# A change to a kernel

A Trainium2 kernel in raw Bass. Each change is traced through the code before it is run; then its result is given, and at the end why.

## The inputs

From the reference program:

~~~python
kernel_name = 'mk_adaln_d1_jaxref_r4_0bc225'
~~~

The reference program's inputs, by name, type and shape:

~~~text
L0_attn_x: float32 [8, 2048, 256]
L0_attn_w_qkv: float32 [256, 1536]
L0_attn_b_qkv: float32 [1536]
L0_attn_w_fc: float32 [512, 256]
L0_attn_b_fc: float32 [256]
L0_attn_gamma: float32 [256]
L0_attn_beta: float32 [256]
L0_ffn_W_r: float32 [256, 256]
L0_ffn_W_k: float32 [256, 256]
L0_ffn_W_v: float32 [256, 256]
L0_ffn_mu_r: float32 [256]
L0_ffn_mu_k: float32 [256]
L0_c: float32 [8, 256]
L0_wmod: float32 [256, 1536]
~~~

## The kernel

This version passes the check below. Parts that the changes do not touch are left out, as marked.

~~~python
from contextlib import ExitStack
import concourse.bass as bass
from concourse import mybir
F32 = mybir.dt.float32
F32R = mybir.dt.float32r
ALU = mybir.AluOpType
ACT = mybir.ActivationFunctionType
AX = mybir.AxisListType.X
P = 128
def adaln_block(nc, x, w_qkv, b_qkv, w_fc, b_fc, gamma, beta, w_r, w_k, w_v, mu_r, mu_k, c, wmod, out):
    B, L, D = x.shape
    HD = w_fc.shape[0]
    DX = 64
    H = HD // DX
    KD = D // P
    NP = H // 2
    CT = 512
    CH = L // CT
    NT = CT // P
    LAST = D - 1
    QK = 2 * HD
    SM_SCALE = float(DX) ** -0.5
    EPS_LN, EPS_ATT = 1e-5, 1e-6
# ... lines 24 to 26 left out
    with ExitStack() as ctx:
        def sb(name, shape):
            return ctx.enter_context(nc.sbuf_tensor(name, shape, F32))
        def part(name, shape):
            return ctx.enter_context(nc.sbuf_tensor(name, shape, F32R))
        def bank(name):
            return ctx.enter_context(nc.psum_tensor(name, [P, 512], F32))
        def sem(name):
            return ctx.enter_context(nc.semaphore(name))
# ... lines 36 to 60 left out
        scratch = nc.dram_tensor("row_scratch", [B, 5 * D + QK], F32)
        rows = sb("rows", [P, 4, D])
# ... lines 63 to 90 left out
        x2 = sb("x2", [P, CH, NT, D])
# ... lines 92 to 106 left out
        NR = 5 * D + QK
        CB, CA, QB, GB = 0, D, 2 * D, 2 * D + QK
# ... lines 109 to 141 left out
        row8_stored = sem("row8_stored")
        gates_loaded = sem("gates_loaded")
        ca_loaded = sem("ca_loaded")
        edge_loaded = sem("edge_loaded")
        now_ready = sem("now_ready")
        now_step = sem("now_step")
        prep_step = sem("prep_step")
# ... lines 149 to 175 left out
        att_done = sem("att_done")
# ... lines 177 to 180 left out
        x2_ready = sem("x2_ready")
# ... lines 182 to 195 left out
        k_done = sem("k_done")
# ... lines 197 to 203 left out
        ro_ready = sem("ro_ready")
        y_ready = sem("y_ready")
        y_stored = [sem(f"y_stored{s}") for s in range(2)]
        def wait_past(eng, semaphore, count):
            if not isinstance(count, int) or count > 0:
                eng.wait_ge(semaphore, count)
        block = ctx.enter_context(nc.Block())
        @block.sync
        def _(sp):
            def load_x(b, j):
                sp.dma_start(x_in[:, j], x_v[b, j]).then_inc(x_loaded[j], 16)
            def load_ca(b):
                src = scratch[b, CA:CA + D].partition_broadcast(P)
                sp.dma_start(rows[:, 3], src).then_inc(ca_loaded, 16)
                sp.dma_start(wqk_aug[P - 1:P, KD - 1, :], scratch[b, QB:QB + QK].unsqueeze(0)).then_inc(edge_loaded, 16)
                sp.dma_start(res[P - 1:P, KD - 1, :], scratch[b, CB:CB + D].unsqueeze(0)).then_inc(edge_loaded, 16)
            def load_gates(b):
                src = scratch[b, GB:GB + 3 * D].partition_broadcast(P)
                sp.dma_start(rows[:, 0:3].rearrange("p r d -> p (r d)"), src).then_inc(gates_loaded, 16)
            def next_x(b, j):
                sp.wait_ge(z_ready, CH * (b - 1) + j + 1)
                sp.wait_ge(xb_ready, CH * (b - 1) + j + 1)
                load_x(b, j)
            def next_ca(b):
                sp.wait_ge(m_ready, b)
                sp.wait_ge(wv_ready, b)
                load_ca(b)
            def next_gates(b):
                sp.wait_ge(xb_ready, CH * b)
                sp.wait_ge(now_ready, b)
                load_gates(b)
            def store_y(b, j):
                sp.wait_ge(y_ready, CH * b + j + 1)
                sp.dma_start(out_v[b, j], y[:, j % 2]).then_inc(y_stored[j % 2], 16)
            def row_steps(b):
                next_ca(b + 1)
                next_gates(b + 1)
                next_x(b + 2, 0)
                next_x(b + 2, 1)
                next_x(b + 2, 2)
                store_y(b, 0)
                next_x(b + 2, 3)
                for j in range(1, CH):
                    store_y(b, j)
            wmod_v = wmod.rearrange("(k p) n -> p k n", p=P)
            sp.dma_start(c_sb, c).then_inc(c_loaded, 16)
            load_x(0, 0)
            sp.dma_start(wmod_sb[:, :, 0:2 * D], wmod_v[:, :, 0:2 * D]).then_inc(wmod_a_loaded, 16)
            load_x(0, 1)
            load_x(0, 2)
            sp.dma_start(wmod_sb[:, :, 2 * D:6 * D], wmod_v[:, :, 2 * D:6 * D]).then_inc(wmod_b_loaded, 16)
            load_x(0, 3)
            for n, w in enumerate((w_r, w_k, w_v)):
                sp.dma_start(w_ffn[:, n], w.rearrange("(k p) n -> p k n", p=P)).then_inc(ffn_loaded, 16)
            sp.wait_ge(row8_a_ready, 1)
            sp.dma_start(scratch[:, 0:GB], row8[:, 0:GB]).then_inc(row8_stored, 16)
            sp.wait_ge(row8_stored, 16)
            load_ca(0)
            sp.wait_ge(row8_b_ready, 1)
            sp.dma_start(scratch[:, GB:NR], row8[:, GB:NR]).then_inc(row8_stored, 16)
            sp.wait_ge(row8_stored, 32)
            load_gates(0)
            for j in range(CH):
                next_x(1, j)
            row_steps(0)
            with sp.Fori(1, B - 2) as b:
                row_steps(b)
            next_ca(B - 1)
            next_gates(B - 1)
            for b in (B - 2, B - 1):
                for j in range(CH):
                    store_y(b, j)
            for s in range(2):
                sp.wait_ge(y_stored[s], 16 * B * CH // 2)
        @block.gpsimd
        def _(pool):
# ... lines 280 to 313 left out
            def rstd_a(b, j):
                layernorm_factors(CH * b + j, st_a[:, j], ag_a[:, j], st_a_done, ag_a_step, rs_a_ready, EPS_LN)
            def rstd_2(b, j):
                i, ag = CH * b + j, ag_2[:, j % 2]
                layernorm_factors(i, st_2[:, j % 2], ag, st_2_done, ag_2_step, rs_2_step, EPS_LN)
                nc.gpsimd.tensor_tensor(ag[:, 0], ag[:, 3], minus_one[:], ALU.mult).then_inc(rs_2_step, 1)
                pool.wait_ge(rs_2_step, 2 * i + 2)
                nc.gpsimd.tensor_tensor(ag[:, 1], ag[:, 0], ag[:, 7], ALU.mult).then_inc(rs_2_ready, 1)
            def rstd_o(b, j):
                i, s = CH * b + j, j % 2
                pool.wait_ge(ssq_ready, i + 1)
                nc.gpsimd.tensor_tensor(ve_o[:, s], ssq[:, s], eps_att[:], ALU.add).then_inc(ve_o_done, 1)
                pool.wait_ge(ve_o_done, i + 1)
                nc.gpsimd.tensor_tensor(rs_o[:, s], ve_o[:, s], neg_half[:], ALU.pow).then_inc(rs_o_ready, 1)
            def make_xb(b, j, first=False):
                pool.wait_ge(x_loaded[j], 16 * (b + 1))
                pool.wait_ge(gates_loaded, 16 * (b + 1))
                if not first:
                    pool.wait_ge(x2_ready, CH * (b - 1) + j + 1)
                nc.gpsimd.tensor_tensor(xb[:, j], x_in[:, j], rows[:, 1].unsqueeze(1).to_broadcast([P, NT, D]),
                                        ALU.add).then_inc(xb_ready, 1)
            def prep_wv(b):
                pool.wait_ge(ca_loaded, 16 * (b + 1))
                wait_past(pool, m_ready, b)
                nc.gpsimd.tensor_tensor(wv_aug[:], wv_t[:], rows[:, 3].unsqueeze(1).to_broadcast([P, NP, D]),
                                        ALU.mult).then_inc(wv_step, 1)
                pool.wait_ge(wv_step, 2 * b + 1)
                nc.gpsimd.tensor_tensor(wv_aug[:, :, 0:LAST], wv_aug[:, :, 0:LAST],
                                        wv_aug[:, :, LAST:D].to_broadcast([P, NP, LAST]), ALU.subtract).then_inc(wv_step, 1)
                pool.wait_ge(wv_step, 2 * b + 2)
                nc.gpsimd.tensor_copy(wv_aug[:, :, LAST], vb_col[:, :, b]).then_inc(wv_ready, 1)
            def low_xk(b, j):
                i = CH * b + j
                pool.wait_ge(xk_hi_ready, i + 1)
                nc.gpsimd.tensor_tensor(xk_lo[:], xk, xk_hi[:].bitcast(F32), ALU.subtract).then_inc(xk_lo_ready, 1)
            def add_y(b, j):
                i, s = CH * b + j, j % 2
                pool.wait_ge(ro_ready, 2 * i + 2)
                nc.gpsimd.tensor_tensor(y[:, s], y[:, s], x2[:, j], ALU.add).then_inc(y_ready, 1)
            def row_steps(b, near, far):
                n = b + 1
                rstd_o(b, 0)
                rstd_2(b, 0)
                rstd_o(b, 1)
                if near:
                    make_xb(n, 0)
                rstd_2(b, 1)
                rstd_o(b, 2)
                low_xk(b, 0)
                if near:
                    make_xb(n, 1)
                rstd_2(b, 2)
                if near:
                    make_xb(n, 2)
                rstd_o(b, 3)
                low_xk(b, 1)
                add_y(b, 0)
                rstd_2(b, 3)
                if near:
                    make_xb(n, 3)
                if far:
                    rstd_a(n + 1, 0)
                    rstd_a(n + 1, 1)
                low_xk(b, 2)
                if near:
                    prep_wv(n)
                add_y(b, 1)
                if far:
                    rstd_a(n + 1, 2)
                    rstd_a(n + 1, 3)
                low_xk(b, 3)
                add_y(b, 2)
                add_y(b, 3)
            build_constants()
            for j in range(CH):
                rstd_a(0, j)
# ... lines 390 to 393 left out
                make_xb(0, j, first=True)
            for j in range(CH):
                rstd_a(1, j)
            row_steps(0, True, True)
            with pool.Fori(1, B - 2) as b:
                row_steps(b, True, True)
            row_steps(B - 2, True, False)
            row_steps(B - 1, False, False)
        @block.scalar
        def _(act):
            def load_weights():
                act.dma_start(wqkv_sb[:], w_qkv.rearrange("(k p) n -> p k n", p=P)).then_inc(wqkv_loaded, 16)
                act.dma_start(bqk8, b_qkv[0:QK].partition_broadcast(B)).then_inc(bias_loaded, 16)
                act.dma_start(bfc8, b_fc.partition_broadcast(B)).then_inc(bias_loaded, 16)
            def load_more():
                with nc.allow_non_contiguous_dma(reason="three short vectors onto partitions"):
                    act.dma_start(bv_col[:], b_qkv[QK:3 * HD].rearrange("(n p) -> p n", p=P)).then_inc(small_loaded, 16)
                    act.dma_start(mu_col[:, 0], mu_r.rearrange("(k p) -> p k", p=P)).then_inc(small_loaded, 16)
                    act.dma_start(mu_col[:, 1], mu_k.rearrange("(k p) -> p k", p=P)).then_inc(small_loaded, 16)
                act.dma_start(wqk_last[:], w_qkv[LAST, 0:QK].partition_broadcast(P)).then_inc(small_loaded, 16)
                act.dma_start(gamma8, gamma.partition_broadcast(B)).then_inc(small_loaded, 16)
                act.dma_start(beta8, beta.partition_broadcast(B)).then_inc(small_loaded, 16)
                act.dma_start(wfc_c[:], w_fc.rearrange("(n p) d -> p n d", p=P)).then_inc(wfc_loaded, 16)
            def tanh_c():
                act.wait_ge(c_turned, 1)
                nc.scalar.activation(th_c[:], work[0][:, 0:KD * B], ACT.Tanh, scale=0.5).then_inc(c_tanh, 1)
            def copy_weights(first, dsts):
                for n, (dst, src) in enumerate(dsts):
                    act.wait_ge(w_turned, first + n + 1)
                    nc.scalar.activation(dst.rearrange("p a d -> p (a d)"), src[:], ACT.Copy).then_inc(w_copied, 1)
            def copy_z_t(b, j):
                i = CH * b + j
                for h in range(KD):
                    act.wait_ge(z_turned, 2 * i + h + 1)
                    nc.scalar.activation(z_t[:, j, h], tr[h][:], ACT.Copy).then_inc(z_t_ready, 1)
            def copy_gram(b):
                act.wait_ge(z_used, CH * (b + 1))
                nc.scalar.activation(g_sb[:, 0], gram[:, 0:D], ACT.Copy)
                nc.scalar.activation(g_sb[:, 1, P:D], gram[:, D:D + P], ACT.Copy).then_inc(g_up_ready, 1)
            def copy_gram_low(b):
                act.wait_ge(gram_turned, b + 1)
                nc.scalar.activation(g_sb[:, 1, 0:P], gram[:, D + P:2 * D], ACT.Copy).then_inc(g_ready, 1)
            def copy_gq(b):
                for m in range(KD):
                    act.wait_ge(gq_done, 2 * b + m + 1)
                    nc.scalar.activation(gq[:, m], att[m][:], ACT.Copy).then_inc(gq_ready, 1)
            def exps(b):
                act.wait_ge(s_dif_ready, b + 1)
                nc.scalar.activation(s_exp[:], s_dif[:], ACT.Exp, scale=SM_SCALE).then_inc(exp_done, 1)
            def copy_pv(b):
                for g in range(2):
                    act.wait_ge(pv_done, 2 * b + g + 1)
                    nc.scalar.activation(pv_t[:, 2 * g:2 * g + 2].rearrange("p n d -> p (n d)"), att[g][:],
                                         ACT.Copy).then_inc(pv_ready, 1)
            def squares(b, j):
                i, s = CH * b + j, j % 2
                for t in range(NT):
                    if t % 2 == 0:
                        act.wait_ge(att_done, 2 * i + t // 2 + 1)
                    sq = nc.scalar.activation(x2[:, j, t], att[t // 2][:, (t % 2) * D:(t % 2 + 1) * D], ACT.Square,
                                              scale=float(D) ** -0.5, accum_out=ssq[:, s, t:t + 1])
                sq.then_inc(ssq_ready, 1)
            def copy_h2(b, j):
                i = CH * b + j
                for h in range(KD):
                    act.wait_ge(z2_turned, 2 * i + h + 1)
                    nc.scalar.activation(h2t[:, h, 1 + j * CT:1 + (j + 1) * CT], tr[h][:], ACT.Identity,
                                         bias=mod_now[:, h:h + 1], scale=mod_now[:, 2 + h:3 + h]).then_inc(h2_ready, 1)
            def split_x(b, j):
                i = CH * b + j
                act.wait_ge(xr_mixed, i + 1)
                nc.scalar.activation(xr_hi[:], xr[:], ACT.Copy).then_inc(xr_hi_ready, 1)
                act.wait_ge(xk_mixed, i + 1)
                nc.scalar.activation(xk_hi[:], xk, ACT.Copy).then_inc(xk_hi_ready, 1)
            def take_r(b, j):
                i, s = CH * b + j, j % 2
                wait_past(act, y_stored[s], 16 * (2 * b + j // 2))
                for q in range(2):
                    act.wait_ge(r_done, 2 * i + q + 1)
                    nc.scalar.activation(y[:, s, 2 * q:2 * q + 2].rearrange("p t d -> p (t d)"), work[2 - 2 * q][:],
                                         ACT.Tanh, scale=0.5).then_inc(th_ready, 1)
            def take_k(b, j):
                i = CH * b + j
                for h in range(KD):
                    act.wait_ge(k_done, 2 * i + h + 1)
                    nc.scalar.activation(work[1 + h][:], work[1 + h][:], ACT.Relu).then_inc(k_pos_ready, 1)
                    act.wait_ge(k_pos_ready, 2 * i + h + 1)
                    nc.scalar.activation(work[1 + h][:], work[1 + h][:], ACT.Square).then_inc(k_sq_ready, 1)
                    act.wait_ge(k_sq_ready, 2 * i + h + 1)
                    nc.scalar.activation(k_hi[:, h], work[1 + h][:], ACT.Copy).then_inc(k_hi_ready, 1)
            def prep_base_qk(b):
# ... lines 485 to 489 left out
                ins.then_inc(prep_base, 1)
            def make_z2(b, j):
                i, s = CH * b + j, j % 2
                act.wait_ge(rs_2_ready, i + 1)
                for t in range(NT):
                    ins = nc.scalar.activation(z2[:, t], x2[:, j, t], ACT.Identity, bias=ag_2[:, s, 1, t:t + 1],
                                               scale=ag_2[:, s, 7, t:t + 1])
                ins.then_inc(z2_ready, 1)
            def row_steps(b, near):
                n = b + 1
                squares(b, 0)
                if near:
                    copy_z_t(n, 0)
                    prep_base_qk(n)
                squares(b, 1)
                if near:
                    copy_z_t(n, 1)
                make_z2(b, 0)
                copy_h2(b, 0)
                squares(b, 2)
                if near:
                    copy_z_t(n, 2)
                split_x(b, 0)
                make_z2(b, 1)
                take_r(b, 0)
                take_k(b, 0)
                copy_h2(b, 1)
                squares(b, 3)
                split_x(b, 1)
                if near:
                    copy_z_t(n, 3)
                    copy_gram(n)
                make_z2(b, 2)
                take_r(b, 1)
                if near:
                    copy_gram_low(n)
                take_k(b, 1)
                copy_h2(b, 2)
                if near:
                    copy_gq(n)
                split_x(b, 2)
                make_z2(b, 3)
                take_r(b, 2)
                take_k(b, 2)
                copy_h2(b, 3)
                if near:
                    exps(n)
                    copy_pv(n)
                split_x(b, 3)
                take_r(b, 3)
                take_k(b, 3)
            load_weights()
            tanh_c()
            load_more()
# ... lines 544 to 552 left out
            exps(0)
            copy_weights(2, [(w_rk_hi[:, 0], work[0]), (w_rk_hi[:, 1], work[1]), (w_v_t[:], work[2])])
            copy_pv(0)
            row_steps(0, True)
            with act.Fori(1, B - 1) as b:
                row_steps(b, True)
            row_steps(B - 1, False)
        @block.vector
        def _(dve):
            def make_silu():
                dve.wait_ge(c_tanh, 1)
                nc.vector.scalar_tensor_tensor(silu_u[:], th_c[:], 1.0, work[0][:, 0:KD * B], ALU.add,
                                               ALU.mult).then_inc(row8_step, 1)
                dve.wait_ge(row8_step, 1)
                nc.vector.tensor_scalar(silu[:], silu_u[:], 0.5, None, ALU.mult).then_inc(silu_ready, 1)
# ... lines 568 to 621 left out
            def stats_a(b, j):
                i = CH * b + j
                dve.wait_ge(x_loaded[j], 16 * (b + 1))
                for t in range(NT):
                    ins = nc.vector.bn_stats(st_a[:, j, t], x_in[:, j, t])
                ins.then_inc(st_a_done, 1)
            def make_z(b, j, first=False):
                i = CH * b + j
                dve.wait_ge(rs_a_ready, i + 1)
                if not (first and j < 2):
                    dve.wait_ge(z_used, i - 1)
                for t in range(NT):
                    ins = nc.vector.tensor_scalar(z[:, j % 2, t, 0:LAST], x_in[:, j, t, 0:LAST], ag_a[:, j, 3, t:t + 1],
                                                  ag_a[:, j, 7, t:t + 1], ALU.subtract, ALU.mult)
                ins.then_inc(z_ready, 1)
            def make_x2(b, j):
                i, s = CH * b + j, j % 2
                wait_past(dve, xk_mixed, CH * b + max(j - 1, 0))
                dve.wait_ge(rs_o_ready, i + 1)
                for t in range(NT):
                    ins = nc.vector.scalar_tensor_tensor(t_buf[:, t], att[t // 2][:, (t % 2) * D:(t % 2 + 1) * D],
                                                         rs_o[:, s, t:t + 1], g_row[:], ALU.mult, ALU.mult)
                ins.then_inc(t_done, 1)
                dve.wait_ge(t_done, i + 1)
                dve.wait_ge(xb_ready, i + 1)
                nc.vector.tensor_tensor(x2[:, j], t_buf[:], xb[:, j], ALU.add).then_inc(x2_ready, 1)
            def stats_2(b, j):
                i, s = CH * b + j, j % 2
                dve.wait_ge(x2_ready, i + 1)
                for t in range(NT):
                    ins = nc.vector.bn_stats(st_2[:, s, t], x2[:, j, t])
                ins.then_inc(st_2_done, 1)
            def mix(b, j):
                i = CH * b + j
                dve.wait_ge(x2_ready, CH * b + min(j + 2, CH))
                dve.wait_ge(h2_ready, 2 * i + 2)
                prev = h2t[:, :, j * CT:(j + 1) * CT]
                nc.vector.tensor_tensor(dif, h2t[:, :, 1 + j * CT:1 + (j + 1) * CT], prev, ALU.subtract).then_inc(dif_done, 1)
                dve.wait_ge(dif_done, i + 1)
                for n, (dst, ready) in enumerate(((xr, xr_mixed), (xk, xk_mixed))):
                    for h in range(KD):
                        ins = nc.vector.scalar_tensor_tensor(dst[:, h], dif[:, h], mu_col[:, n, h:h + 1], prev[:, h],
                                                             ALU.mult, ALU.add)
                    ins.then_inc(ready, 1)
            def low_xr(b, j):
                i = CH * b + j
                dve.wait_ge(xr_hi_ready, i + 1)
                nc.vector.tensor_tensor(xr_lo[:], xr[:], xr_hi[:].bitcast(F32), ALU.subtract).then_inc(xr_lo_ready, 1)
            def low_k(b, j):
                i = CH * b + j
                for h in range(KD):
                    dve.wait_ge(k_hi_ready, 2 * i + h + 1)
                    nc.vector.tensor_tensor(k_lo[:, h], work[1 + h][:], k_hi[:, h].bitcast(F32), ALU.subtract).then_inc(k_lo_ready, 1)
            def gate_o(b, j):
                i, s = CH * b + j, j % 2
                dve.wait_ge(th_ready, 2 * i + 2)
                for q in range(2):
                    dve.wait_ge(o_done, 2 * i + q + 1)
                    half = y[:, s, 2 * q:2 * q + 2].rearrange("p t d -> p (t d)")
                    nc.vector.scalar_tensor_tensor(half, half, 1.0, work[q][:], ALU.add, ALU.mult).then_inc(ro_ready, 1)
            def take_g(b):
                dve.wait_ge(gates_loaded, 16 * (b + 1))
                nc.vector.tensor_copy(g_row[:], rows[:, 0])
                nc.vector.tensor_copy(mod_now[:], mod_col[:, 4:8, b]).then_inc(now_step, 1)
                dve.wait_ge(now_step, 3 * b + 1)
            def take_wvf(b):
                wait_past(dve, x2_ready, CH * b + 1)
                nc.vector.tensor_tensor(wvf, w_v_t[:], rows[:, 2].unsqueeze(1).to_broadcast([P, KD, D]),
                                        ALU.mult).then_inc(now_step, 1)
                dve.wait_ge(now_step, 3 * b + 2)
                nc.vector.tensor_copy(wvf_hi[:], wvf).then_inc(now_step, 1)
                dve.wait_ge(now_step, 3 * b + 3)
                nc.vector.tensor_tensor(wvf_lo[:], wvf, wvf_hi[:].bitcast(F32), ALU.subtract).then_inc(now_ready, 1)
                dve.wait_ge(now_ready, b + 1)
            def prep_now(b):
                dve.wait_ge(ca_loaded, 16 * (b + 1))
                nc.vector.tensor_scalar(neg_d[:], rows[:, 3, LAST:D], -1.0, None, ALU.mult).then_inc(prep_step, 1)
                nc.vector.tensor_copy(d_now[:], mod_col[:, 2:4, b]).then_inc(prep_step, 1)
            def prep_qk(b):
                dve.wait_ge(prep_base, b + 1)
                for k in range(KD):
                    n = P if k < KD - 1 else P - 1
                    nc.vector.scalar_tensor_tensor(wqk_aug[0:n, k], wqkv_sb[0:n, k, 0:QK], d_now[0:n, k:k + 1],
                                                   wqk_aug[0:n, k], ALU.mult, ALU.add)
                    ins = nc.vector.scalar_tensor_tensor(res[0:n, k], last_c[0:n], neg_d[0:n], res[0:n, k],
                                                         ALU.mult, ALU.add)
                ins.then_inc(qk_ready, 1)
# ... lines 709 to 714 left out
            def softmax_dif(b):
                dve.wait_ge(score_done, b + 1)
                for g in range(2):
                    lo = g * DX
                    block = gram[lo:lo + DX, :].rearrange("p (n e) -> p n e", n=NP)[:, :, lo:lo + DX]
                    nc.vector.tensor_reduce(s_max[lo:lo + DX], block, AX, ALU.max).then_inc(sm_step, 1)
                dve.wait_ge(sm_step, 4 * b + 2)
                for g in range(2):
                    lo = g * DX
                    block = gram[lo:lo + DX, :].rearrange("p (n e) -> p n e", n=NP)[:, :, lo:lo + DX]
                    ins = nc.vector.tensor_tensor(s_dif[lo:lo + DX], block,
                                                  s_max[lo:lo + DX].unsqueeze(2).to_broadcast([DX, NP, DX]), ALU.subtract)
                ins.then_inc(s_dif_ready, 1)
            def softmax_norm(b):
                dve.wait_ge(exp_done, b + 1)
                nc.vector.tensor_reduce(s_sum[:], s_exp[:], AX, ALU.add).then_inc(sm_step, 1)
                dve.wait_ge(sm_step, 4 * b + 3)
                nc.vector.reciprocal(s_inv[:], s_sum[:]).then_inc(sm_step, 1)
                dve.wait_ge(sm_step, 4 * b + 4)
                for g in range(2):
                    lo = g * DX
                    ins = nc.vector.tensor_tensor(attn[lo:lo + DX, :, lo:lo + DX], s_exp[lo:lo + DX],
                                                  s_inv[lo:lo + DX].unsqueeze(2).to_broadcast([DX, NP, DX]), ALU.mult)
                ins.then_inc(attn_ready, 1)
            def make_m(b):
                dve.wait_ge(m_done, b + 1)
                dve.wait_ge(edge_loaded, 32 * (b + 1))
                nc.vector.tensor_tensor(m_sb[:].rearrange("p k d -> p (k d)"), gram[:],
                                        res[:].rearrange("p k d -> p (k d)"), ALU.add).then_inc(m_ready, 1)
            def row_steps(b, near, far):
                n = b + 1
                take_g(b)
                if near:
                    prep_now(n)
                make_x2(b, 0)
                stats_2(b, 0)
                take_wvf(b)
                if near:
                    make_z(n, 2)
                    prep_qk(n)
                make_x2(b, 1)
                mix(b, 0)
                stats_2(b, 1)
                low_xr(b, 0)
                make_x2(b, 2)
                stats_2(b, 2)
                low_k(b, 0)
                if near:
                    make_z(n, 3)
                mix(b, 1)
                low_xr(b, 1)
                make_x2(b, 3)
                gate_o(b, 0)
                stats_2(b, 3)
                low_k(b, 1)
                mix(b, 2)
                if far:
                    stats_a(n + 1, 0)
                low_xr(b, 2)
                if far:
                    stats_a(n + 1, 1)
                gate_o(b, 1)
                if far:
                    make_z(n + 1, 0)
                    make_z(n + 1, 1)
                low_k(b, 2)
                if near:
                    softmax_dif(n)
                    softmax_norm(n)
                mix(b, 3)
                if far:
                    stats_a(n + 1, 2)
                low_xr(b, 3)
                gate_o(b, 2)
                if far:
                    stats_a(n + 1, 3)
                if near:
                    make_m(n)
                low_k(b, 3)
                gate_o(b, 3)
            make_silu()
            stats_a(0, 0)
            take_mod_col(0, mod_a_done)
# ... lines 798 to 822 left out
            make_m(0)
            dve.wait_ge(mod_col_ready, 2)
            dve.wait_ge(w_copied, 5)
            row_steps(0, True, True)
            with dve.Fori(1, B - 2) as b:
                row_steps(b, True, True)
            row_steps(B - 2, True, False)
            row_steps(B - 1, False, False)
        @block.tensor
        def _(pe):
            mm = nc.tensor.matmul
# ... lines 834 to 838 left out
            def turn_c():
                pe.wait_ge(ident_ready, 1)
                pe.wait_ge(c_loaded, 16)
                for k in range(KD):
                    ins = nc.tensor.transpose(work[0][:, k * B:(k + 1) * B], c_sb[:, k * P:(k + 1) * P], ident[0:B, 0:B])
                ins.then_inc(c_turned, 1)
# ... lines 845 to 897 left out
            def turn_and_gram(b, j, first=False):
                i = CH * b + j
                pe.wait_ge(z_ready, i + 1)
                if first or j == 1:
                    wait_past(pe, z_t_ready, 2 * i)
                elif j == 0:
                    wait_past(pe, h2_ready, 2 * CH * (b - 1))
                else:
                    pe.wait_ge(h2_ready, 2 * (CH * (b - 1) + j - 1))
                for h in range(KD):
                    for t in range(NT):
                        ins = nc.tensor.transpose(tr[h][:, t * P:(t + 1) * P], z[:, j % 2, t, h * P:(h + 1) * P], ident[:])
                    ins.then_inc(z_turned, 1)
                if j == 0 and not first:
                    pe.wait_ge(m_ready, b)
                for t in range(NT):
                    for k in range(KD):
                        ins = mm(gram[:, k * D:(k + 1) * D - k * P], z[:, j % 2, t, k * P:(k + 1) * P], z[:, j % 2, t, k * P:D],
                                 start=(j == 0 and t == 0 and k == 0), stop=(j == CH - 1 and t == NT - 1),
                                 skip_group_check=True)
                ins.then_inc(z_used, 1)
            def attention(b, j):
                i = CH * b + j
                pe.wait_ge(m_ready, b + 1)
                pe.wait_ge(z_t_ready, 2 * i + 2)
                wait_past(pe, t_done, i)
                for q in range(2):
                    for t in (2 * q, 2 * q + 1):
                        for k in range(KD):
                            ins = mm(att[q][:, (t % 2) * D:(t % 2 + 1) * D], z_t[:, j, k, t * P:(t + 1) * P], m_sb[:, k],
                                     start=(k == 0), stop=(k == KD - 1))
                    ins.then_inc(att_done, 1)
            def turn_z2(b, j, last):
                i = CH * b + j
                pe.wait_ge(z2_ready, i + 1)
                if not last and j < CH - 1:
                    pe.wait_ge(z_t_ready, 2 * (i + 1 + CH) + 2)
                else:
                    wait_past(pe, h2_ready, 2 * i)
                for h in range(KD):
                    for t in range(NT):
                        ins = nc.tensor.transpose(tr[h][:, t * P:(t + 1) * P], z2[:, t, h * P:(h + 1) * P], ident[:])
                    ins.then_inc(z2_turned, 1)
            def ffn_r(b, j):
                i = CH * b + j
                pe.wait_ge(xr_lo_ready, i + 1)
                for q in range(2):
                    if q == 1:
                        wait_past(pe, ro_ready, 2 * i - 1)
                    for t in (2 * q, 2 * q + 1):
                        tile = slice(t * P, (t + 1) * P)
                        for ch in range(KD):
                            ins = mm3(work[2 - 2 * q][:, (t % 2) * D:(t % 2 + 1) * D],
                                      (xr_hi[:, ch, tile], xr_lo[:, ch, tile], w_rk_hi[:, 0, ch], w_rk_lo[:, 0, ch]),
                                      start=(ch == 0), stop=(ch == KD - 1))
                    ins.then_inc(r_done, 1)
            def ffn_k(b, j):
                i = CH * b + j
                pe.wait_ge(xk_lo_ready, i + 1)
                for dh in range(KD):
                    if dh == 0:
                        wait_past(pe, ro_ready, 2 * i)
                    else:
                        pe.wait_ge(th_ready, 2 * i + 1)
                    rows_dh = slice(dh * P, (dh + 1) * P)
                    for ch in range(KD):
                        ins = mm3(work[1 + dh][:],
                                  (w_rk_hi[:, 1, ch, rows_dh], w_rk_lo[:, 1, ch, rows_dh], xk_hi[:, ch], xk_lo[:, ch]),
                                  start=(ch == 0), stop=(ch == KD - 1))
                    ins.then_inc(k_done, 1)
            def ffn_out(b, j):
                i = CH * b + j
                pe.wait_ge(now_ready, b + 1)
                pe.wait_ge(k_lo_ready, 2 * i + 2)
                pe.wait_ge(th_ready, 2 * i + 2)
                for q in range(2):
                    for t in (2 * q, 2 * q + 1):
                        tile = slice(t * P, (t + 1) * P)
                        for ch in range(KD):
                            ins = mm3(work[q][:, (t % 2) * D:(t % 2 + 1) * D],
                                      (k_hi[:, ch, tile], k_lo[:, ch, tile], wvf_hi[:, ch], wvf_lo[:, ch]),
                                      start=(ch == 0), stop=(ch == KD - 1))
                    ins.then_inc(o_done, 1)
            def turn_gram(b):
                pe.wait_ge(g_up_ready, b + 1)
                nc.tensor.transpose(gram[:, D + P:2 * D], g_sb[:, 0, P:D], ident[:]).then_inc(gram_turned, 1)
# ... lines 984 to 992 left out
            def scores(b):
                pe.wait_ge(gq_ready, 2 * b + 2)
                for p in range(NP):
                    for m in range(KD):
                        ins = mm(gram[:, p * P:(p + 1) * P], gq[:, m, p * P:(p + 1) * P], wqk_aug[:, m, HD + p * P:HD + (p + 1) * P],
                                 start=(m == 0), stop=(m == KD - 1))
                ins.then_inc(score_done, 1)
            def wv_attn(b):
                pe.wait_ge(attn_ready, b + 1)
                pe.wait_ge(wv_ready, b + 1)
                for p in range(NP):
                    ins = mm(att[p // 2][:, (p % 2) * D:(p % 2 + 1) * D], attn[:, p], wv_aug[:, p], start=True, stop=True)
                    if p % 2:
                        ins.then_inc(pv_done, 1)
            def make_m(b):
                pe.wait_ge(pv_ready, 2 * b + 2)
                for k in range(KD):
                    for p in range(NP):
                        ins = mm(gram[:, k * D:(k + 1) * D], pv_t[:, p, k * P:(k + 1) * P], wfc_c[:, p], start=(p == 0), stop=(p == NP - 1))
                ins.then_inc(m_done, 1)
            def row_steps(b, first, last):
                n = b + 1
                attention(b, 0)
                if not first:
                    ffn_out(b - 1, 3)
                if not last:
                    turn_and_gram(n, 0)
                attention(b, 1)
                if not last:
                    turn_and_gram(n, 1)
                turn_z2(b, 0, last)
                attention(b, 2)
                if not last:
                    turn_and_gram(n, 2)
                ffn_r(b, 0)
                ffn_k(b, 0)
                turn_z2(b, 1, last)
                attention(b, 3)
                ffn_out(b, 0)
                if not last:
                    turn_and_gram(n, 3)
                ffn_r(b, 1)
                if not last:
                    turn_gram(n)
                ffn_k(b, 1)
                turn_z2(b, 2, last)
                if not last:
                    gram_q(n)
                ffn_out(b, 1)
                ffn_r(b, 2)
                ffn_k(b, 2)
                if not last:
                    scores(n)
                turn_z2(b, 3, last)
                ffn_out(b, 2)
                if not last:
                    wv_attn(n)
                    make_m(n)
                ffn_r(b, 3)
                ffn_k(b, 3)
                if last:
                    ffn_out(b, 3)
            turn_c()
            mod_a()
            turn_and_gram(0, 0, first=True)
# ... lines 1058 to 1074 left out
            with pe.Fori(1, B - 1) as b:
                row_steps(b, False, False)
            row_steps(B - 1, False, True)
_INS = ['L0_attn_x', 'L0_attn_w_qkv', 'L0_attn_b_qkv', 'L0_attn_w_fc', 'L0_attn_b_fc', 'L0_attn_gamma', 'L0_attn_beta',
        'L0_ffn_W_r', 'L0_ffn_W_k', 'L0_ffn_W_v', 'L0_ffn_mu_r', 'L0_ffn_mu_k', 'L0_c', 'L0_wmod']
def kernel(**inputs):
    import numpy as _np
# ... lines 1082 to 1086 left out
    for name in _INS:
        a = _np.ascontiguousarray(inputs[name])
        arrays[f"in_{name}_dram"] = a
        args.append(nc.dram_tensor(f"in_{name}_dram", a.shape, _mybir.dt.from_np(a.dtype), kind="ExternalInput").ap())
    shape = arrays["in_L0_attn_x_dram"].shape
    args.append(nc.dram_tensor("out_0_dram", shape, _mybir.dt.float32, kind="ExternalOutput").ap())
# ... lines 1093 to 1096 left out
~~~

## The check

Each version is built for the chip and then run in the instruction-level simulator with its race detector on. The run must end, and the outputs must be finite and agree with the reference within bounds. A version can fail by a data race, a semaphore race, a deadlock, NaN or inf, wrong values, a read of memory that it has not written, or a refusal by the build. The simulator fills memory that was never written with NaN and refuses most reads of bytes that still belong to an earlier tile.

## Change 1, to the kernel above

~~~diff
--- before.py
+++ after.py
@@ -142,6 +142,7 @@
         row8_stored = sem("row8_stored")
         gates_loaded = sem("gates_loaded")
         ca_loaded = sem("ca_loaded")
+        gb_loaded = sem("gb_loaded")
         edge_loaded = sem("edge_loaded")
         now_ready = sem("now_ready")
         now_step = sem("now_step")
@@ -218,8 +219,11 @@
                 sp.dma_start(wqk_aug[P - 1:P, KD - 1, :], scratch[b, QB:QB + QK].unsqueeze(0)).then_inc(edge_loaded, 16)
                 sp.dma_start(res[P - 1:P, KD - 1, :], scratch[b, CB:CB + D].unsqueeze(0)).then_inc(edge_loaded, 16)
             def load_gates(b):
-                src = scratch[b, GB:GB + 3 * D].partition_broadcast(P)
-                sp.dma_start(rows[:, 0:3].rearrange("p r d -> p (r d)"), src).then_inc(gates_loaded, 16)
+                src = scratch[b, GB:GB + 2 * D].partition_broadcast(P)
+                sp.dma_start(rows[:, 0:2].rearrange("p r d -> p (r d)"), src).then_inc(gates_loaded, 16)
+            def load_gb(b):
+                src = scratch[b, GB + 2 * D:NR].partition_broadcast(P)
+                sp.dma_start(rows[:, 2], src).then_inc(gb_loaded, 16)
             def next_x(b, j):
                 sp.wait_ge(z_ready, CH * (b - 1) + j + 1)
                 sp.wait_ge(xb_ready, CH * (b - 1) + j + 1)
@@ -230,21 +234,28 @@
                 load_ca(b)
             def next_gates(b):
                 sp.wait_ge(xb_ready, CH * b)
+                sp.wait_ge(now_step, 3 * b - 2)
+                load_gates(b)
+            def next_gb(b):
                 sp.wait_ge(now_ready, b)
-                load_gates(b)
+                load_gb(b)
             def store_y(b, j):
                 sp.wait_ge(y_ready, CH * b + j + 1)
                 sp.dma_start(out_v[b, j], y[:, j % 2]).then_inc(y_stored[j % 2], 16)
-            def row_steps(b):
-                next_ca(b + 1)
+            def row_steps(b, first):
                 next_gates(b + 1)
+                if not first:
+                    store_y(b - 1, 2)
                 next_x(b + 2, 0)
                 next_x(b + 2, 1)
+                if not first:
+                    store_y(b - 1, 3)
+                next_gb(b + 1)
                 next_x(b + 2, 2)
+                next_x(b + 2, 3)
                 store_y(b, 0)
-                next_x(b + 2, 3)
-                for j in range(1, CH):
-                    store_y(b, j)
+                store_y(b, 1)
+                next_ca(b + 2)
             wmod_v = wmod.rearrange("(k p) n -> p k n", p=P)
             sp.dma_start(c_sb, c).then_inc(c_loaded, 16)
             load_x(0, 0)
@@ -263,13 +274,17 @@
             sp.dma_start(scratch[:, GB:NR], row8[:, GB:NR]).then_inc(row8_stored, 16)
             sp.wait_ge(row8_stored, 32)
             load_gates(0)
+            load_gb(0)
             for j in range(CH):
                 next_x(1, j)
-            row_steps(0)
+            next_ca(1)
+            row_steps(0, True)
             with sp.Fori(1, B - 2) as b:
-                row_steps(b)
-            next_ca(B - 1)
+                row_steps(b, False)
             next_gates(B - 1)
+            store_y(B - 3, 2)
+            store_y(B - 3, 3)
+            next_gb(B - 1)
             for b in (B - 2, B - 1):
                 for j in range(CH):
                     store_y(b, j)
@@ -350,40 +365,43 @@
                 i, s = CH * b + j, j % 2
                 pool.wait_ge(ro_ready, 2 * i + 2)
                 nc.gpsimd.tensor_tensor(y[:, s], y[:, s], x2[:, j], ALU.add).then_inc(y_ready, 1)
-            def row_steps(b, near, far):
+            def row_steps(b, first, near, far):
                 n = b + 1
                 rstd_o(b, 0)
+                if not first:
+                    low_xk(b - 1, 3)
+                    add_y(b - 1, 2)
                 rstd_2(b, 0)
+                if near:
+                    prep_wv(n)
                 rstd_o(b, 1)
                 if near:
                     make_xb(n, 0)
                 rstd_2(b, 1)
+                if near:
+                    make_xb(n, 1)
                 rstd_o(b, 2)
                 low_xk(b, 0)
-                if near:
-                    make_xb(n, 1)
+                if not first:
+                    add_y(b - 1, 3)
                 rstd_2(b, 2)
                 if near:
                     make_xb(n, 2)
                 rstd_o(b, 3)
                 low_xk(b, 1)
+                rstd_2(b, 3)
+                if near:
+                    make_xb(n, 3)
                 add_y(b, 0)
-                rstd_2(b, 3)
-                if near:
-                    make_xb(n, 3)
                 if far:
                     rstd_a(n + 1, 0)
+                low_xk(b, 2)
+                if far:
                     rstd_a(n + 1, 1)
-                low_xk(b, 2)
-                if near:
-                    prep_wv(n)
                 add_y(b, 1)
                 if far:
                     rstd_a(n + 1, 2)
                     rstd_a(n + 1, 3)
-                low_xk(b, 3)
-                add_y(b, 2)
-                add_y(b, 3)
             build_constants()
             for j in range(CH):
                 rstd_a(0, j)
@@ -394,11 +412,14 @@
                 make_xb(0, j, first=True)
             for j in range(CH):
                 rstd_a(1, j)
-            row_steps(0, True, True)
+            row_steps(0, True, True, True)
             with pool.Fori(1, B - 2) as b:
-                row_steps(b, True, True)
-            row_steps(B - 2, True, False)
-            row_steps(B - 1, False, False)
+                row_steps(b, False, True, True)
+            row_steps(B - 2, False, True, False)
+            row_steps(B - 1, False, False, False)
+            low_xk(B - 1, 3)
+            add_y(B - 1, 2)
+            add_y(B - 1, 3)
         @block.scalar
         def _(act):
             def load_weights():
@@ -447,6 +468,8 @@
                                          ACT.Copy).then_inc(pv_ready, 1)
             def squares(b, j):
                 i, s = CH * b + j, j % 2
+                if j == CH - 1:
+                    wait_past(act, y_ready, CH * b)
                 for t in range(NT):
                     if t % 2 == 0:
                         act.wait_ge(att_done, 2 * i + t // 2 + 1)
@@ -459,10 +482,12 @@
                     act.wait_ge(z2_turned, 2 * i + h + 1)
                     nc.scalar.activation(h2t[:, h, 1 + j * CT:1 + (j + 1) * CT], tr[h][:], ACT.Identity,
                                          bias=mod_now[:, h:h + 1], scale=mod_now[:, 2 + h:3 + h]).then_inc(h2_ready, 1)
-            def split_x(b, j):
+            def split_xr(b, j):
                 i = CH * b + j
                 act.wait_ge(xr_mixed, i + 1)
                 nc.scalar.activation(xr_hi[:], xr[:], ACT.Copy).then_inc(xr_hi_ready, 1)
+            def split_xk(b, j):
+                i = CH * b + j
                 act.wait_ge(xk_mixed, i + 1)
                 nc.scalar.activation(xk_hi[:], xk, ACT.Copy).then_inc(xk_hi_ready, 1)
             def take_r(b, j):
@@ -495,49 +520,55 @@
                     ins = nc.scalar.activation(z2[:, t], x2[:, j, t], ACT.Identity, bias=ag_2[:, s, 1, t:t + 1],
                                                scale=ag_2[:, s, 7, t:t + 1])
                 ins.then_inc(z2_ready, 1)
-            def row_steps(b, near):
+            def row_steps(b, first, near):
                 n = b + 1
                 squares(b, 0)
                 if near:
                     copy_z_t(n, 0)
                     prep_base_qk(n)
+                if not first:
+                    take_r(b - 1, 3)
+                    take_k(b - 1, 3)
+                make_z2(b, 0)
                 squares(b, 1)
                 if near:
                     copy_z_t(n, 1)
-                make_z2(b, 0)
                 copy_h2(b, 0)
+                split_xr(b, 0)
                 squares(b, 2)
                 if near:
                     copy_z_t(n, 2)
-                split_x(b, 0)
+                split_xk(b, 0)
                 make_z2(b, 1)
                 take_r(b, 0)
                 take_k(b, 0)
                 copy_h2(b, 1)
                 squares(b, 3)
-                split_x(b, 1)
+                make_z2(b, 2)
+                split_xr(b, 1)
                 if near:
                     copy_z_t(n, 3)
                     copy_gram(n)
-                make_z2(b, 2)
+                split_xk(b, 1)
+                if near:
+                    copy_gram_low(n)
+                copy_h2(b, 2)
                 take_r(b, 1)
-                if near:
-                    copy_gram_low(n)
+                make_z2(b, 3)
                 take_k(b, 1)
-                copy_h2(b, 2)
                 if near:
                     copy_gq(n)
-                split_x(b, 2)
-                make_z2(b, 3)
+                split_xr(b, 2)
+                split_xk(b, 2)
+                copy_h2(b, 3)
+                if near:
+                    exps(n)
                 take_r(b, 2)
+                if near:
+                    copy_pv(n)
                 take_k(b, 2)
-                copy_h2(b, 3)
-                if near:
-                    exps(n)
-                    copy_pv(n)
-                split_x(b, 3)
-                take_r(b, 3)
-                take_k(b, 3)
+                split_xr(b, 3)
+                split_xk(b, 3)
             load_weights()
             tanh_c()
             load_more()
@@ -553,10 +584,12 @@
             exps(0)
             copy_weights(2, [(w_rk_hi[:, 0], work[0]), (w_rk_hi[:, 1], work[1]), (w_v_t[:], work[2])])
             copy_pv(0)
-            row_steps(0, True)
+            row_steps(0, True, True)
             with act.Fori(1, B - 1) as b:
-                row_steps(b, True)
-            row_steps(B - 1, False)
+                row_steps(b, False, True)
+            row_steps(B - 1, False, False)
+            take_r(B - 1, 3)
+            take_k(B - 1, 3)
         @block.vector
         def _(dve):
             def make_silu():
@@ -653,6 +686,7 @@
                 ins.then_inc(st_2_done, 1)
             def mix(b, j):
                 i = CH * b + j
+                wait_past(dve, k_done, 2 * i)
                 dve.wait_ge(x2_ready, CH * b + min(j + 2, CH))
                 dve.wait_ge(h2_ready, 2 * i + 2)
                 prev = h2t[:, :, j * CT:(j + 1) * CT]
@@ -685,7 +719,8 @@
                 nc.vector.tensor_copy(mod_now[:], mod_col[:, 4:8, b]).then_inc(now_step, 1)
                 dve.wait_ge(now_step, 3 * b + 1)
             def take_wvf(b):
-                wait_past(dve, x2_ready, CH * b + 1)
+                dve.wait_ge(x2_ready, CH * b + 3)
+                dve.wait_ge(gb_loaded, 16 * (b + 1))
                 nc.vector.tensor_tensor(wvf, w_v_t[:], rows[:, 2].unsqueeze(1).to_broadcast([P, KD, D]),
                                         ALU.mult).then_inc(now_step, 1)
                 dve.wait_ge(now_step, 3 * b + 2)
@@ -741,57 +776,58 @@
                 dve.wait_ge(edge_loaded, 32 * (b + 1))
                 nc.vector.tensor_tensor(m_sb[:].rearrange("p k d -> p (k d)"), gram[:],
                                         res[:].rearrange("p k d -> p (k d)"), ALU.add).then_inc(m_ready, 1)
-            def row_steps(b, near, far):
+            def row_steps(b, first, near, far):
                 n = b + 1
                 take_g(b)
                 if near:
                     prep_now(n)
                 make_x2(b, 0)
                 stats_2(b, 0)
-                take_wvf(b)
+                if near:
+                    prep_qk(n)
+                if not first:
+                    low_k(b - 1, 3)
                 if near:
                     make_z(n, 2)
-                    prep_qk(n)
                 make_x2(b, 1)
+                stats_2(b, 1)
+                if near:
+                    make_z(n, 3)
                 mix(b, 0)
-                stats_2(b, 1)
                 low_xr(b, 0)
+                if not first:
+                    gate_o(b - 1, 3)
                 make_x2(b, 2)
                 stats_2(b, 2)
+                take_wvf(b)
                 low_k(b, 0)
-                if near:
-                    make_z(n, 3)
                 mix(b, 1)
+                make_x2(b, 3)
                 low_xr(b, 1)
-                make_x2(b, 3)
+                stats_2(b, 3)
                 gate_o(b, 0)
-                stats_2(b, 3)
-                low_k(b, 1)
-                mix(b, 2)
                 if far:
                     stats_a(n + 1, 0)
+                    stats_a(n + 1, 1)
+                mix(b, 2)
+                low_k(b, 1)
                 low_xr(b, 2)
-                if far:
-                    stats_a(n + 1, 1)
+                if near:
+                    softmax_dif(n)
                 gate_o(b, 1)
+                if near:
+                    softmax_norm(n)
                 if far:
                     make_z(n + 1, 0)
                     make_z(n + 1, 1)
+                    stats_a(n + 1, 2)
+                    stats_a(n + 1, 3)
                 low_k(b, 2)
                 if near:
-                    softmax_dif(n)
-                    softmax_norm(n)
+                    make_m(n)
                 mix(b, 3)
-                if far:
-                    stats_a(n + 1, 2)
+                gate_o(b, 2)
                 low_xr(b, 3)
-                gate_o(b, 2)
-                if far:
-                    stats_a(n + 1, 3)
-                if near:
-                    make_m(n)
-                low_k(b, 3)
-                gate_o(b, 3)
             make_silu()
             stats_a(0, 0)
             take_mod_col(0, mod_a_done)
@@ -823,11 +859,13 @@
             make_m(0)
             dve.wait_ge(mod_col_ready, 2)
             dve.wait_ge(w_copied, 5)
-            row_steps(0, True, True)
+            row_steps(0, True, True, True)
             with dve.Fori(1, B - 2) as b:
-                row_steps(b, True, True)
-            row_steps(B - 2, True, False)
-            row_steps(B - 1, False, False)
+                row_steps(b, False, True, True)
+            row_steps(B - 2, False, True, False)
+            row_steps(B - 1, False, False, False)
+            low_k(B - 1, 3)
+            gate_o(B - 1, 3)
         @block.tensor
         def _(pe):
             mm = nc.tensor.matmul
@@ -1013,11 +1051,14 @@
             def row_steps(b, first, last):
                 n = b + 1
                 attention(b, 0)
+                if not last:
+                    turn_and_gram(n, 0)
+                if not first:
+                    ffn_r(b - 1, 3)
+                    ffn_k(b - 1, 3)
+                attention(b, 1)
                 if not first:
                     ffn_out(b - 1, 3)
-                if not last:
-                    turn_and_gram(n, 0)
-                attention(b, 1)
                 if not last:
                     turn_and_gram(n, 1)
                 turn_z2(b, 0, last)
@@ -1031,27 +1072,24 @@
                 ffn_out(b, 0)
                 if not last:
                     turn_and_gram(n, 3)
-                ffn_r(b, 1)
+                turn_z2(b, 2, last)
                 if not last:
                     turn_gram(n)
+                ffn_r(b, 1)
                 ffn_k(b, 1)
-                turn_z2(b, 2, last)
                 if not last:
                     gram_q(n)
+                turn_z2(b, 3, last)
+                if not last:
+                    scores(n)
                 ffn_out(b, 1)
                 ffn_r(b, 2)
+                if not last:
+                    wv_attn(n)
                 ffn_k(b, 2)
                 if not last:
-                    scores(n)
-                turn_z2(b, 3, last)
+                    make_m(n)
                 ffn_out(b, 2)
-                if not last:
-                    wv_attn(n)
-                    make_m(n)
-                ffn_r(b, 3)
-                ffn_k(b, 3)
-                if last:
-                    ffn_out(b, 3)
             turn_c()
             mod_a()
             turn_and_gram(0, 0, first=True)
@@ -1075,6 +1113,9 @@
             with pe.Fori(1, B - 1) as b:
                 row_steps(b, False, False)
             row_steps(B - 1, False, True)
+            ffn_r(B - 1, 3)
+            ffn_k(B - 1, 3)
+            ffn_out(B - 1, 3)
 _INS = ['L0_attn_x', 'L0_attn_w_qkv', 'L0_attn_b_qkv', 'L0_attn_w_fc', 'L0_attn_b_fc', 'L0_attn_gamma', 'L0_attn_beta',
         'L0_ffn_W_r', 'L0_ffn_W_k', 'L0_ffn_W_v', 'L0_ffn_mu_r', 'L0_ffn_mu_k', 'L0_c', 'L0_wmod']
 def kernel(**inputs):
~~~

### Trace

1. Hunks in order.
- New semaphore `gb_loaded`.
- `load_gates` now fills `rows[:, 0:2]`; new `load_gb` fills `rows[:, 2]`.
- `next_gates` waits `now_step >= 3b-2`; `next_gb` keeps `now_ready >= b`. The SP row is reordered, stores 2 and 3 are deferred, and `next_ca` runs a row ahead.
- SP prologue and tail adjusted.
- Pool: `low_xk(b-1,3)`, `add_y(b-1,2)` and `add_y(b-1,3)` move into row b; `prep_wv` moves earlier.
- ACT `squares` gains a `y_ready` wait for j=3 (`x2`).
- `split_x` is split in two; ACT defers `take_r` and `take_k` of chunk 3.
- DVE `mix` gains a `k_done` wait; `take_wvf` waits `x2_ready >= CH*b+3` and `gb_loaded`.
- DVE defers `low_k` and `gate_o` of chunk 3.
- PE defers `ffn_r` and `ffn_k` of chunk 3 and moves `ffn_out(b-1,3)`.

2. Constants. `CH = L // CT` and `NT = CT // P`, with L = 2048, `CT = 512` and `P = 128`, give CH=4, NT=4; two `att_done` increments per chunk. Definitions of `xk`, `dif`, `wvf` and `t_buf` are left out, so aliasing among them is not judged.

3. Gate rows. `NR = 5D+QK`, `GB = 2D+QK`, so `GB+2D:NR` is D wide and matches `rows[:, 2]`. `now_step` gains 3 per row: one in `take_g`, two in `take_wvf`. `take_g(b-1)` brings it to 3(b-1)+1 = 3b-2, after the `g_row` copy on the same engine; `xb_ready >= 4b` covers the readers of `rows[:, 1]`. `rows[:, 2]` is rewritten after `now_ready >= b` and read after `gb_loaded >= 16(b+1)`. Both rows are ordered.

4. `wvf_hi`/`wvf_lo` against `ffn_out(b-1,3)`. `take_wvf(b)` waits `x2_ready >= 4b+3`, which follows `attention(b,2)`, issued on PE after `ffn_out(b-1,3)`. The Trainium skill, "PSUM — Partial Sum Buffer", states that matmuls start and complete in program order, which closes it.

5. Can SP block another engine? `store_y(b-1,2)` needs `add_y(b-1,2)`, early in pool row b, and sits behind `next_gates(b+1)`.
- `next_gates(b+1)` waits `xb_ready >= 4(b+1)`, from `make_xb(b,3)` in pool row b-1, and `take_g(b)`. Neither depends on the store.
- Pool `make_xb(b+1,0)` needs that load and gets it.
- `next_x(b+2,0)` needs `make_xb(b+1,0)`, before `add_y(b-1,3)` on pool; `next_x(b+2,3)` needs `make_xb(b+1,3)`, before `add_y(b,0)`.
- ACT `take_r(b,1)` needs `store_y(b-1,3)`, issued after `next_x(b+2,1)`, whose inputs come earlier.
- `next_ca(b+2)` needs `make_m(b+1)`, late in row b; its consumers are in row b+1.

No cycle through SP appears.

6. PSUM `tr`. `turn_z2(b,0)` waits `z_t_ready >= 2(i+1+CH)+2`, which is `copy_z_t(n,1)`, in ACT after `squares(b,1)`. `turn_z2(b,2)` now follows `turn_and_gram(n,3)` and waits `copy_z_t(n,3)`. `turn_and_gram(n,3)` waits `h2_ready >= 2(4b+2)`, which is `copy_h2(b,1)`. `turn_z2(b,3)` waits `copy_h2(b,2)`. `turn_and_gram(n,0)` waits `copy_h2(b-1,3)`. Each transpose follows the previous evacuation.

7. Readers of `x2`. Slot j is written by ACT `squares(b,j)` (a `Square` output into `x2[:, j, t]`), then by DVE `make_x2`. It is read last by pool `add_y(b,j)`. So `squares(b,j)` must follow the completion of `add_y(b-1,j)`. The new wait covers only j=3: `y_ready >= 4b` is `add_y(b-1,3)`. In the old order all four adds came before `rstd_o(b,0)`. Slots 0, 1 and 2 need checking.

8. Slot 2, with b=1. `add_y(0,2)` is in pool row 1, followed by `rstd_2(1,0)`. That runs waits on its own steps and raises `rs_2_ready`; ACT `make_z2(1,0)` waits for it, before `squares(1,2)`. In addition, ACT `take_r(1,0)` waits `y_stored[0] >= 32`, but it comes after `squares(1,2)`, so that wait does not order them. The Trainium skill, "GPSIMD Engine Reference", warns that consecutive Pool instructions are no barrier between cores, but an increment fires when all eight cores complete that instruction. Each core runs its instructions in order over its own partitions, so the later increment covers the earlier read. Closed.

9. Slots 0 and 1. `add_y(b-1,0)` precedes `low_xk(b-1,2)`, then `ffn_k(b-1,2)` on PE, then `attention(b,0)`, then `squares(b,0)`: ordered. `add_y(b-1,1)` precedes `low_xk(b-1,3)`, then `ffn_k(b-1,3)`, `attention(b,1)`, `squares(b,1)`: ordered too.

10. `mod_now`, b=1. DVE `take_g(1)` overwrites it, and ACT `copy_h2(0,3)` reads it. `mix(0,3)` waits `h2_ready >= 8` and precedes `take_g(1)`. Closed by that wait.

11. `xr`/`xk` and their halves. `mix(b,j)` waits `k_done >= 2i`, so `ffn_k` of chunk i-1 has finished, and `ffn_r` and `low_xk` with it. For `mix(1,0)`, `k_done >= 8` comes from `ffn_k(0,3)`, which needs pool `low_xk(0,3)`, after `rstd_o(1,0)`, after `squares(1,0)`. It also needs `th_ready >= 7` from `take_r(0,3)`, after `prep_base_qk(1)`, and `y_stored[1] >= 16`. All are reachable; the waits inside `prep_base_qk` are left out.

12. `work` banks and `k_hi`. `ffn_r(1,0)` writes `work[2]` for q=0 with no `ro_ready` wait; its last reader is `low_k(0,3)`, which precedes `low_xr(1,0)` on DVE. For q=1 it waits `ro_ready >= 7`, and `ffn_k(1,0)` waits 8, both from `gate_o(0,3)`, right after `low_xr(1,0)`. Mid-row: `ffn_r(b,2)` follows `low_xr(b,2)`, after `low_k(b,1)`, and `gate_o(b,1)` sits behind `softmax_dif(n)`. `scores(n)` precedes `ffn_out(b,1)` on PE, so nothing blocks. `low_xr(b,1)` follows `low_k(b,0)`.

13. `att` banks. `gram_q(n)` is left out. `wv_attn(n)` needs `softmax_norm(n)`, after `gate_o(b,1)`, and `ffn_r(b,2)` precedes it: consistent. `attention(n,0)` waits `m_ready`, behind `copy_pv`. `make_x2(b,0)` waits `xk_mixed >= 4b` from `mix(b-1,3)`, earlier on DVE.

14. `wqk_aug`, `res`, `rows[:, 3]`. `load_ca(b+2)` waits `m_ready >= b+2` and `wv_ready >= b+2`, so `scores`, `make_m` and `prep_wv` of b+1 are done. `prep_wv(n)` waits `m_ready >= n`, after `wv_attn(b)`. Is the edge row loaded before PE reads it? `prep_now(n)` waits only `ca_loaded`, but `edge_loaded` handling in the unseen `gram_q` cannot be judged. `ag_a` slots: `rstd_a(n+1,j)` follows `stats_a`, which follows `make_z(n,j)` on DVE.

15. `y` and `st_2`. `take_r(0,3)` waits `y_stored[1] >= 16`, `take_r(1,1)` waits 32. SP issues `store_y(0,3)` only after `y_ready >= 4`, which follows `take_r(0,3)`, so one store per semaphore is in flight. `stats_2(b,2)` follows `mix(b,0)`, behind `rstd_2(b,0)`. `stats_2(b,3)` follows `mix(b,1)`. `rs_o` slot 0: `rstd_o(b,2)` follows `attention(b,2)`, which waits `t_done`. `z2`: `make_z2(b,3)` follows `copy_h2(b,2)`, and `make_z2(b,2)` follows `copy_h2(b,1)`.

16. Tails. For the last row the deferred chunk-3 steps are appended on every engine, and the SP tail stores (B-3,2), (B-3,3), then eight more. Each `y_stored` reaches 16·2B.

17. Weighing. No cycle and no unordered pair was found in the printed lines. The riskiest moved access is the pool read of `x2[:, 3]` in `add_y(b-1,3)`, closed by `wait_past(act, y_ready, CH * b)`. Slot 2 rests on the longer pool chain of step 8. The forecast is a pass, with a data race through unseen aliasing as the main residual risk.

Verdict before the run: it passes the check (chance of passing: 62 in 100).

### Result

The version passed the check.

## Why change 1 passed

A near version failed with a data race:

~~~text
RaceCondition: Single-core race (core 0)
WRITE(x2) without proper synchronization with prior op READ(x2) which is Pool instruction #235, but this WRITE is only synchronized with Pool instructions through #234.
Prior Instruction I-738 :  PL TensorTensor wait:S[ro_ready]>=R[Pool_tmp_735] out=[dt.float32@y_set+1024:[[2048, 128], [1, 1024]]] in=[dt.float32@y_set+1024:[[2048, 128], [1, 1024]], dt.float32@x2_set+3072:[[4096, 128], [1, 1024]]] op=AluOpType.add  update:S[y_ready]++1
[cut]
~~~

From that version to this one:

~~~diff
--- before.py
+++ after.py
@@ -469,4 +469,6 @@
             def squares(b, j):
                 i, s = CH * b + j, j % 2
+                if j == CH - 1:
+                    wait_past(act, y_ready, CH * b)
                 for t in range(NT):
                     if t % 2 == 0:
~~~

The riskiest place is `x2[:, 3]`. Its last reader, Pool `add_y(b - 1, 3)`, now runs in row b, directly after `low_xk(b, 0)`. ACT `squares(b, 3)` writes its `Square` output into the same slot. The rule comes from the code and the message: a write into a reused slot that another engine read last needs a semaphore chain from that reader's completion.

The message names the reader. `x2_set+3072` with 1024 elements is slot 3, `y_set+1024` is `y[:, 1]`, and it increments `y_ready`. The writer is cut from the message. Of the two printed writers of `x2`, `make_x2(b, 3)` waits on `rs_o_ready` from `rstd_o(b, 3)`, which follows the add on Pool, so the unordered one is `squares`. It is synchronised only through Pool #234, one short of #235. That fits the chain `low_xk(b, 0)`, `xk_lo_ready`, `ffn_k(b, 0)`, `k_done`, `take_k(b, 0)`, which starts one Pool instruction before the add.

`wait_past(act, y_ready, CH * b)` closes the gap, since count 4b is that add's increment. It does not deadlock, because neither `gate_o(b - 1, 3)`, on which the add waits, nor the Pool steps ahead of the add need anything from `squares(b, 3)`.

In the earlier kernel the add ended Pool's row, so `rstd_2(b, 0)` and `make_z2(b, 0)` ordered it. Slots 0 to 2 still have such chains. The chip was not run.

The trace in hindsight. Step 11 slips on an index: in ACT row 1 the call just ahead of `take_r(0, 3)` is `prep_base_qk(2)`, not `prep_base_qk(1)`. Step 7 decided it: it paired `squares(b, j)` with `add_y(b - 1, j)` and matched `y_ready >= 4b` to slot 3. Steps 8 and 9 closed slots 2, 0 and 1. Steps 2, 11, 13 and 14 rested on left-out lines: the definitions of `xk`, `dif`, `wvf` and `t_buf`, and the waits in `prep_base_qk` and `gram_q`. The pass settles the aliasing and edge-row doubts for the simulator only.

To carry over. When a raw Bass reschedule defers a buffer's last reader into the next loop trip, check each slot separately for a semaphore chain from that reader's completion to the next writer. A chain that starts one instruction earlier on the reader's engine does not order them.
